# How the Pool engine tracks completion of its per-quarter embedding gathers before continuing with the folds

A Trainium2 kernel in raw Bass, reviewed for correctness before it was run.

## The reference

~~~python
import numpy as np
import jax
import jax.numpy as jnp
def _softmax(x, axis=-1):
    return jax.nn.softmax(x, axis=axis)
def _gelu(x):
    return jax.nn.gelu(x, approximate=True)
def _silu(x):
    return jax.nn.silu(x)
def _sigmoid(x):
    return jax.nn.sigmoid(x)
def _layernorm(x, axis=-1, eps=1e-05):
    m = jnp.mean(x, axis=axis, keepdims=True)
    v = jnp.var(x, axis=axis, keepdims=True)
    return (x - m) / jnp.sqrt(v + eps)
def _scatter_add(tgt, idx, src, axis=0):
    return tgt.at[idx].add(src)
def _segment_sum(src, seg, n):
    return jax.ops.segment_sum(src, seg, n)
kernel_name = 'mk_dlrm_tower_d1_rec_r8_5aebca'
def setup_inputs(seed: int=0):
    np.random.seed(seed)
    _w = jnp.asarray
    def _rec_inputs():
        import jax
        import jax.numpy as jnp
        _tk = jax.random.key(seed)
        dense_ctx = jax.random.normal(jax.random.fold_in(_tk, 190), (2048, 16), jnp.float32)
        ids = jnp.stack([jax.random.randint(jax.random.fold_in(_tk, 200 + f), (2048,), 0, v, jnp.int32) for f, v in enumerate([1250, 1250, 125000, 125000, 12500, 125000, 125000, 125000, 1250, 12500, 12500, 12500, 12500, 12500, 1000, 1000, 125000, 12500, 1000, 1000, 1250, 12500, 1250, 12500, 12500, 1250, 125000, 125000, 1250, 1250, 12500, 12500, 12500, 125000, 125000, 1250, 125000, 1250, 1250])], axis=1)
        tbl_0 = 0.05 * jax.random.normal(jax.random.fold_in(_tk, 500 + 0), (1250, 16), jnp.float32)
        tbl_1 = 0.05 * jax.random.normal(jax.random.fold_in(_tk, 500 + 1), (1250, 16), jnp.float32)
        tbl_2 = 0.05 * jax.random.normal(jax.random.fold_in(_tk, 500 + 2), (125000, 16), jnp.float32)
        tbl_3 = 0.05 * jax.random.normal(jax.random.fold_in(_tk, 500 + 3), (125000, 16), jnp.float32)
        tbl_4 = 0.05 * jax.random.normal(jax.random.fold_in(_tk, 500 + 4), (12500, 16), jnp.float32)
        tbl_5 = 0.05 * jax.random.normal(jax.random.fold_in(_tk, 500 + 5), (125000, 16), jnp.float32)
        tbl_6 = 0.05 * jax.random.normal(jax.random.fold_in(_tk, 500 + 6), (125000, 16), jnp.float32)
        tbl_7 = 0.05 * jax.random.normal(jax.random.fold_in(_tk, 500 + 7), (125000, 16), jnp.float32)
        tbl_8 = 0.05 * jax.random.normal(jax.random.fold_in(_tk, 500 + 8), (1250, 16), jnp.float32)
        tbl_9 = 0.05 * jax.random.normal(jax.random.fold_in(_tk, 500 + 9), (12500, 16), jnp.float32)
        tbl_10 = 0.05 * jax.random.normal(jax.random.fold_in(_tk, 500 + 10), (12500, 16), jnp.float32)
        tbl_11 = 0.05 * jax.random.normal(jax.random.fold_in(_tk, 500 + 11), (12500, 16), jnp.float32)
        tbl_12 = 0.05 * jax.random.normal(jax.random.fold_in(_tk, 500 + 12), (12500, 16), jnp.float32)
        tbl_13 = 0.05 * jax.random.normal(jax.random.fold_in(_tk, 500 + 13), (12500, 16), jnp.float32)
        tbl_14 = 0.05 * jax.random.normal(jax.random.fold_in(_tk, 500 + 14), (1000, 16), jnp.float32)
        tbl_15 = 0.05 * jax.random.normal(jax.random.fold_in(_tk, 500 + 15), (1000, 16), jnp.float32)
        tbl_16 = 0.05 * jax.random.normal(jax.random.fold_in(_tk, 500 + 16), (125000, 16), jnp.float32)
        tbl_17 = 0.05 * jax.random.normal(jax.random.fold_in(_tk, 500 + 17), (12500, 16), jnp.float32)
        tbl_18 = 0.05 * jax.random.normal(jax.random.fold_in(_tk, 500 + 18), (1000, 16), jnp.float32)
        tbl_19 = 0.05 * jax.random.normal(jax.random.fold_in(_tk, 500 + 19), (1000, 16), jnp.float32)
        tbl_20 = 0.05 * jax.random.normal(jax.random.fold_in(_tk, 500 + 20), (1250, 16), jnp.float32)
        tbl_21 = 0.05 * jax.random.normal(jax.random.fold_in(_tk, 500 + 21), (12500, 16), jnp.float32)
        tbl_22 = 0.05 * jax.random.normal(jax.random.fold_in(_tk, 500 + 22), (1250, 16), jnp.float32)
        tbl_23 = 0.05 * jax.random.normal(jax.random.fold_in(_tk, 500 + 23), (12500, 16), jnp.float32)
        tbl_24 = 0.05 * jax.random.normal(jax.random.fold_in(_tk, 500 + 24), (12500, 16), jnp.float32)
        tbl_25 = 0.05 * jax.random.normal(jax.random.fold_in(_tk, 500 + 25), (1250, 16), jnp.float32)
        tbl_26 = 0.05 * jax.random.normal(jax.random.fold_in(_tk, 500 + 26), (125000, 16), jnp.float32)
        tbl_27 = 0.05 * jax.random.normal(jax.random.fold_in(_tk, 500 + 27), (125000, 16), jnp.float32)
        tbl_28 = 0.05 * jax.random.normal(jax.random.fold_in(_tk, 500 + 28), (1250, 16), jnp.float32)
        tbl_29 = 0.05 * jax.random.normal(jax.random.fold_in(_tk, 500 + 29), (1250, 16), jnp.float32)
        tbl_30 = 0.05 * jax.random.normal(jax.random.fold_in(_tk, 500 + 30), (12500, 16), jnp.float32)
        tbl_31 = 0.05 * jax.random.normal(jax.random.fold_in(_tk, 500 + 31), (12500, 16), jnp.float32)
        tbl_32 = 0.05 * jax.random.normal(jax.random.fold_in(_tk, 500 + 32), (12500, 16), jnp.float32)
        tbl_33 = 0.05 * jax.random.normal(jax.random.fold_in(_tk, 500 + 33), (125000, 16), jnp.float32)
        tbl_34 = 0.05 * jax.random.normal(jax.random.fold_in(_tk, 500 + 34), (125000, 16), jnp.float32)
        tbl_35 = 0.05 * jax.random.normal(jax.random.fold_in(_tk, 500 + 35), (1250, 16), jnp.float32)
        tbl_36 = 0.05 * jax.random.normal(jax.random.fold_in(_tk, 500 + 36), (125000, 16), jnp.float32)
        tbl_37 = 0.05 * jax.random.normal(jax.random.fold_in(_tk, 500 + 37), (1250, 16), jnp.float32)
        tbl_38 = 0.05 * jax.random.normal(jax.random.fold_in(_tk, 500 + 38), (1250, 16), jnp.float32)
        _rk = jax.random.fold_in(_tk, 7)
        W_top1 = 0.0606339 * jax.random.normal(jax.random.fold_in(_tk, 801), (272, 512), jnp.float32)
        W_top2 = 0.0441942 * jax.random.normal(jax.random.fold_in(_tk, 802), (512, 256), jnp.float32)
        W_top3 = 0.0625 * jax.random.normal(jax.random.fold_in(_tk, 803), (256, 1), jnp.float32)
        b_top1 = jnp.zeros((512,), jnp.float32)
        b_top2 = jnp.zeros((256,), jnp.float32)
        return (dense_ctx, ids, tbl_0, tbl_1, tbl_2, tbl_3, tbl_4, tbl_5, tbl_6, tbl_7, tbl_8, tbl_9, tbl_10, tbl_11, tbl_12, tbl_13, tbl_14, tbl_15, tbl_16, tbl_17, tbl_18, tbl_19, tbl_20, tbl_21, tbl_22, tbl_23, tbl_24, tbl_25, tbl_26, tbl_27, tbl_28, tbl_29, tbl_30, tbl_31, tbl_32, tbl_33, tbl_34, tbl_35, tbl_36, tbl_37, tbl_38, W_top1, b_top1, W_top2, b_top2, W_top3)
    dense_ctx, ids, tbl_0, tbl_1, tbl_2, tbl_3, tbl_4, tbl_5, tbl_6, tbl_7, tbl_8, tbl_9, tbl_10, tbl_11, tbl_12, tbl_13, tbl_14, tbl_15, tbl_16, tbl_17, tbl_18, tbl_19, tbl_20, tbl_21, tbl_22, tbl_23, tbl_24, tbl_25, tbl_26, tbl_27, tbl_28, tbl_29, tbl_30, tbl_31, tbl_32, tbl_33, tbl_34, tbl_35, tbl_36, tbl_37, tbl_38, W_top1, b_top1, W_top2, b_top2, W_top3 = _rec_inputs()
    def _L0_rec_setup():
        import jax, jax.numpy as jnp
        import numpy as np
        B, F0, D = (256, 39, 16)
        LAYER_SIZES = [128, 128, 128]
        key = jax.random.key(seed)
        ks = jax.random.split(key, 1 + 2 * len(LAYER_SIZES))
        inputs = jax.random.normal(ks[0], (B, F0, D), dtype=jnp.float32)
        out = {'inputs': inputs}
        field_nums = [F0]
        for i, size in enumerate(LAYER_SIZES):
            fk = field_nums[-1]
            fan_in = F0 * fk
            scale = np.sqrt(2.0 / (fan_in + size)).astype(np.float32)
            out[f'w{i}'] = jax.random.normal(ks[1 + 2 * i], (F0, fk, size), dtype=jnp.float32) * scale
            out[f'b{i}'] = jnp.zeros((size,), dtype=jnp.float32)
            field_nums.append(size // 2)
        return out
    _L0_rec_all = _L0_rec_setup()
    _L0_rec_in = {k: v for k, v in _L0_rec_all.items() if k in ('w0', 'w1', 'w2', 'b0', 'b1', 'b2')}
    del _L0_rec_all
    return {'dense_ctx': dense_ctx, 'ids': ids, 'tbl_0': tbl_0, 'tbl_1': tbl_1, 'tbl_2': tbl_2, 'tbl_3': tbl_3, 'tbl_4': tbl_4, 'tbl_5': tbl_5, 'tbl_6': tbl_6, 'tbl_7': tbl_7, 'tbl_8': tbl_8, 'tbl_9': tbl_9, 'tbl_10': tbl_10, 'tbl_11': tbl_11, 'tbl_12': tbl_12, 'tbl_13': tbl_13, 'tbl_14': tbl_14, 'tbl_15': tbl_15, 'tbl_16': tbl_16, 'tbl_17': tbl_17, 'tbl_18': tbl_18, 'tbl_19': tbl_19, 'tbl_20': tbl_20, 'tbl_21': tbl_21, 'tbl_22': tbl_22, 'tbl_23': tbl_23, 'tbl_24': tbl_24, 'tbl_25': tbl_25, 'tbl_26': tbl_26, 'tbl_27': tbl_27, 'tbl_28': tbl_28, 'tbl_29': tbl_29, 'tbl_30': tbl_30, 'tbl_31': tbl_31, 'tbl_32': tbl_32, 'tbl_33': tbl_33, 'tbl_34': tbl_34, 'tbl_35': tbl_35, 'tbl_36': tbl_36, 'tbl_37': tbl_37, 'tbl_38': tbl_38, 'W_top1': W_top1, 'b_top1': b_top1, 'W_top2': W_top2, 'b_top2': b_top2, 'W_top3': W_top3, 'L0_rec_w0': _L0_rec_in['w0'], 'L0_rec_w1': _L0_rec_in['w1'], 'L0_rec_w2': _L0_rec_in['w2'], 'L0_rec_b0': _L0_rec_in['b0'], 'L0_rec_b1': _L0_rec_in['b1'], 'L0_rec_b2': _L0_rec_in['b2']}
def reference(dense_ctx, ids, tbl_0, tbl_1, tbl_2, tbl_3, tbl_4, tbl_5, tbl_6, tbl_7, tbl_8, tbl_9, tbl_10, tbl_11, tbl_12, tbl_13, tbl_14, tbl_15, tbl_16, tbl_17, tbl_18, tbl_19, tbl_20, tbl_21, tbl_22, tbl_23, tbl_24, tbl_25, tbl_26, tbl_27, tbl_28, tbl_29, tbl_30, tbl_31, tbl_32, tbl_33, tbl_34, tbl_35, tbl_36, tbl_37, tbl_38, W_top1, b_top1, W_top2, b_top2, W_top3, L0_rec_w0, L0_rec_w1, L0_rec_w2, L0_rec_b0, L0_rec_b1, L0_rec_b2):
    import jax
    import jax.numpy as jnp
    def _L0_rec_ref(inputs, w0, w1, w2, b0, b1, b2):
        import jax, jax.numpy as jnp
        import numpy as np
        B, F0, D = (256, 39, 16)
        LAYER_SIZES = [128, 128, 128]
        x0 = inputs
        xk = inputs
        params = [(w0, b0), (w1, b1), (w2, b2)]
        n_layers = len(params)
        direct = []
        for idx, (W, b) in enumerate(params):
            z = jnp.einsum('bhd,bkd,hks->bsd', x0, xk, W) + b[None, :, None]
            z = jax.nn.relu(z)
            if idx != n_layers - 1:
                half = z.shape[1] // 2
                xk = z[:, :half, :]
                direct.append(z[:, half:, :])
            else:
                direct.append(z)
        logit = jnp.sum(jnp.concatenate(direct, axis=1), axis=-1)
        return logit
    e = jnp.stack([tbl_0[ids[:, 0]], tbl_1[ids[:, 1]], tbl_2[ids[:, 2]], tbl_3[ids[:, 3]], tbl_4[ids[:, 4]], tbl_5[ids[:, 5]], tbl_6[ids[:, 6]], tbl_7[ids[:, 7]], tbl_8[ids[:, 8]], tbl_9[ids[:, 9]], tbl_10[ids[:, 10]], tbl_11[ids[:, 11]], tbl_12[ids[:, 12]], tbl_13[ids[:, 13]], tbl_14[ids[:, 14]], tbl_15[ids[:, 15]], tbl_16[ids[:, 16]], tbl_17[ids[:, 17]], tbl_18[ids[:, 18]], tbl_19[ids[:, 19]], tbl_20[ids[:, 20]], tbl_21[ids[:, 21]], tbl_22[ids[:, 22]], tbl_23[ids[:, 23]], tbl_24[ids[:, 24]], tbl_25[ids[:, 25]], tbl_26[ids[:, 26]], tbl_27[ids[:, 27]], tbl_28[ids[:, 28]], tbl_29[ids[:, 29]], tbl_30[ids[:, 30]], tbl_31[ids[:, 31]], tbl_32[ids[:, 32]], tbl_33[ids[:, 33]], tbl_34[ids[:, 34]], tbl_35[ids[:, 35]], tbl_36[ids[:, 36]], tbl_37[ids[:, 37]], tbl_38[ids[:, 38]]], axis=1)
    z = _L0_rec_ref(e, L0_rec_w0, L0_rec_w1, L0_rec_w2, L0_rec_b0, L0_rec_b1, L0_rec_b2)
    z = z.reshape(z.shape[0], -1)
    h = jnp.concatenate([z, dense_ctx], axis=1)
    h = jnp.maximum(h @ W_top1 + b_top1, 0.0)
    h = jnp.maximum(h @ W_top2 + b_top2, 0.0)
    y = h @ W_top3
    return y
_drawn_inputs = setup_inputs
def setup_inputs(seed=0):
    import zlib
    import numpy as np
    out = dict(_drawn_inputs(seed))
    spreads = {'b_top1': (0.0, 2.0),
     'b_top2': (0.0, 2.0),
     'L0_rec_b0': (0.0, 0.346),
     'L0_rec_b1': (0.0, 0.527),
     'L0_rec_b2': (0.0, 0.8)}
    factors = {'tbl_0': 8.0,
     'tbl_1': 8.0,
     'tbl_2': 8.0,
     'tbl_3': 8.0,
     'tbl_4': 8.0,
     'tbl_5': 8.0,
     'tbl_6': 8.0,
     'tbl_7': 8.0,
     'tbl_8': 8.0,
     'tbl_9': 8.0,
     'tbl_10': 8.0,
     'tbl_11': 8.0,
     'tbl_12': 8.0,
     'tbl_13': 8.0,
     'tbl_14': 8.0,
     'tbl_15': 8.0,
     'tbl_16': 8.0,
     'tbl_17': 8.0,
     'tbl_18': 8.0,
     'tbl_19': 8.0,
     'tbl_20': 8.0,
     'tbl_21': 8.0,
     'tbl_22': 8.0,
     'tbl_23': 8.0,
     'tbl_24': 8.0,
     'tbl_25': 8.0,
     'tbl_26': 8.0,
     'tbl_27': 8.0,
     'tbl_28': 8.0,
     'tbl_29': 8.0,
     'tbl_30': 8.0,
     'tbl_31': 8.0,
     'tbl_32': 8.0,
     'tbl_33': 8.0,
     'tbl_34': 8.0,
     'tbl_35': 8.0,
     'tbl_36': 8.0,
     'tbl_37': 8.0,
     'tbl_38': 8.0,
     'L0_rec_w0': 8.0,
     'L0_rec_w1': 6.219,
     'L0_rec_w2': 4.701,
     'dense_ctx': 8.0}
    for name, (base, spread) in spreads.items():
        noise = np.random.default_rng([zlib.crc32(name.encode()), seed]).standard_normal(out[name].shape)
        drawn = base * np.exp(spread * noise) if base else spread * noise
        out[name] = jnp.asarray(drawn.astype(out[name].dtype))
    for name, factor in factors.items():
        out[name] = (out[name] * factor).astype(out[name].dtype)
    return out
~~~

## The kernel before

This version failed with a data race:

~~~text
RaceCondition: Serialization hazard (Pool instruction with Q7 core 4 reading SBUF partitions 64-79 then Pool instruction with Q7 core 0 reading SBUF partitions 64-79): the earlier instruction completes at semaphore $106 >= 832 and engine Pool has only waited for $106 >= 624 when the current instruction issues; two Q7 cores both reading, or both writing, the same 16 SBUF partitions at the same time can corrupt data and hang the Pool engine (seen on trn2 hardware). Make the Pool engine wait for the earlier instruction's completion before it issues the current one.
Earlier instruction:
I-341 :  PL DMACopy out=[dt.float32@emb_set+192:[[624, 128], [1, 16]]] in=[dt.float32@tbl_12_in_set:[[16, 12500], [1, 16]], dt.int32@idx_set+12:[[39, 128], [1, 1]], R[Pool_last_index_339]] queue=qPoolDynamic mode=Copy oob_is_err=True cce_op=AluOpType.bypass single_packet=False ant_dge_precooked=False  update:S[gathered]+=16 update:S[gather_issued]++1
Current instruction:
I-369 :  PL TensorTensor wait:S[z_read]>=R[Pool_tmp_366] out=[dt.float32@half_set+16384:[[256, 64], [1, 256]]] in=[dt.float32@direct_set+98816:[[1536, 64], [1, 256]], dt.float32@direct_set+99072:[[1536, 64], [1, 256]]] op=AluOpType.add  update:S[folds]++1
~~~

~~~python
import concourse.bass as bass
from concourse import mybir
from contextlib import ExitStack
F32 = mybir.dt.float32
F32R = mybir.dt.float32r
I32 = mybir.dt.int32
ALU = mybir.AluOpType
ACT = mybir.ActivationFunctionType
BATCH, NF, D, S, K1 = 2048, 39, 16, 128, 64
DENSE, H1, H2 = 16, 512, 256
TB = 128
TILES = BATCH // TB
DC = 4
CPT = D // DC
N = DC * TB
R2 = 2 * NF
NO = 3
R0 = NO * NF
T0 = 7
LAST0 = 2 * NF
T1 = 20
P1, P0, P2 = 10, 4, 10
STEPS = P1 + P0 + P2
L1, L0, L2 = 0, P1, P1 + P0
SPLIT = set()
SEL_AHEAD, COPY_AHEAD = 6, 4
SEL_AHEAD0 = 2
RING = 4
AUX_T, AUX_B = 2, 6
COPY_T, COPY_B = 6, 9
RELU0_AT = 17
SPL = sorted(SPLIT)
NS = len(SPL)
PLAIN = [k for k in range(STEPS) if k not in SPLIT and not L0 <= k < L2]
SELS = P1 + P0
CREDIT = 1
FOLD_CREDIT = 9
def step_no(c, k, last=False):
    return P0 + STEPS * c + k - (P0 if last and k >= L2 else 0)
def splits_to(c, k):
    return NS * c + sum(1 for s in SPL if s <= k)
def group_no(c, layer, last=False):
    return 3 * c + {1: 1, 0: 2, 2: 2 if last else 3}[layer]
PT = dict(step=STEPS * CPT, split=NS * CPT, group=3 * CPT, sel=SELS * CPT, copy=P1 * CPT, aux=2 * CPT)
def build(nc, ids, tables, sel_d, w0a_d, w0b_d, w1_d, w2_d, b_d, dense_d, wt1_d, bt1_d, wt2_d, bt2_d, wt3_d, out):
    ctx = ExitStack()
    with ctx:
        def sb(name, shape, dt=F32):
            return ctx.enter_context(nc.sbuf_tensor(name, shape, dt))
        def pb(name, shape):
            return ctx.enter_context(nc.psum_tensor(name, shape, F32))
        def sem(name):
            return ctx.enter_context(nc.semaphore(name))
        ids_sb = sb("ids_sb", [TB, TILES, NF], I32)
        idx = sb("idx", [TB, NF], I32)
        emb = sb("emb", [TB, NF, D])
        emb2 = sb("emb2", [TB, D, 2, NF])
        x2 = sb("x2", [R2, 2, N], F32R)
        sel = sb("sel", [R2, T0 + 1 + T1, 128], F32R)
        base = sb("base", [R0, N])
        xb = sb("xb", [128, T1, N])
        xk1 = sb("xk1", [128, N])
        xk2 = sb("xk2", [128, N])
        P = sb("P", [128, RING, 2, N])
        Ph = sb("Ph", [128, RING if NS else 1, 2, N if NS else 2], F32R)
        Pl = sb("Pl", [128, RING if NS else 1, 2, N if NS else 2], F32R)
        w0 = sb("w0", [R0, T0, S])
        wp = sb("wp", [128, len(PLAIN), 2, S])
        wh = sb("wh", [128, max(NS, 1), 2, S], F32R)
        wl = sb("wl", [128, max(NS, 1), 2, S], F32R)
        bias = sb("bias", [S, 3])
        direct = sb("direct", [128, 3, DC, TB])
        half = sb("half", [128, 2, TB])
        feat = sb("feat", [128, 2, BATCH])
        ident = sb("ident", [128, 128])
        wt1 = sb("wt1", [128, 2, H1])
        wt1d = sb("wt1d", [DENSE, H1])
        wt2 = sb("wt2", [128, H1 // 128, H2])
        wt3 = sb("wt3", [128, H2 // 128])
        bt1 = sb("bt1", [128, H1 // 128])
        bt2 = sb("bt2", [128, H2 // 128])
        y_sb = sb("y_sb", [1, BATCH])
        xflat = xb[:, :, :].rearrange("p t n -> p (t n)")
        n_sel = (T0 + 1 + T1) * 128
        sel_st = xflat[0:R2, 0:n_sel].rearrange("p (t m) -> p t m", m=128)
        w0b_st = xflat[0:R0, n_sel:n_sel + T0 * S].rearrange("p (t m) -> p t m", m=S)
        o = n_sel + T0 * S
        w_st = xflat[:, o:o + max(NS, 1) * 2 * S].rearrange("p (q j m) -> p q j m", j=2, m=S)
        h1 = xb[:, 0:8, :].rearrange("p (u m) n -> p u m n", u=2)
        h2 = xb[:, 8:12, :].rearrange("p (u m) n -> p u m n", u=2)
        dense = xb[0:DENSE, 12:16, :].rearrange("p t n -> p (t n)")
        xb_ps = pb("xb_ps", [128, 2, 2, N])
        z_ps = pb("z_ps", [128, 2, N])
        aux_ps = pb("aux_ps", [128, N])
        ids_in = sem("ids_in")
        weights_in = sem("weights_in")
        weights_act = sem("weights_act")
        weights_ready = sem("weights_ready")
        idx_ready = sem("idx_ready")
        gather_issued = sem("gather_issued")
        gathered = sem("gathered")
        high_done = sem("high_done")
        emb2_ready = sem("emb2_ready")
        aux_ready = sem("aux_ready")
        aux_copied = sem("aux_copied")
        sel_ready = sem("sel_ready")
        xb_copied = sem("xb_copied")
        products = sem("products")
        rounded = sem("rounded")
        low_ready = sem("low_ready")
        steps_done = sem("steps_done")
        xk1_ready = sem("xk1_ready")
        xk2_ready = sem("xk2_ready")
        z_read = sem("z_read")
        folds = sem("folds")
        dense_in = sem("dense_in")
        m1_ready = sem("m1_ready")
        m1_read = sem("m1_read")
        m2_ready = sem("m2_ready")
        m2_read = sem("m2_read")
        m3_ready = sem("m3_ready")
        m3_read = sem("m3_read")
        out_done = sem("out_done")
        settled = sem("settled")
        block = ctx.enter_context(nc.Block())
        w12 = {1: w1_d, 2: w2_d}
        def dram_pair(k):
            layer, p = (1, k) if k < L0 else (2, k - L2)
            return w12[layer][:, 2 * p:2 * p + 2, :]
        n_loads = 4 + len(PLAIN) + NS + 6
        @block.sync
        def _(sp):
            sp.dma_start(ids_sb[:, :, :], ids.rearrange("(t p) f -> p t f", p=TB)).then_inc(ids_in, 16)
            sp.dma_start(sel_st, sel_d).then_inc(weights_in, 16)
            sp.dma_start(w0[:, :, :], w0a_d).then_inc(weights_in, 16)
            sp.dma_start(w0b_st, w0b_d).then_inc(weights_in, 16)
            sp.dma_start(bias[:, :], b_d).then_inc(weights_in, 16)
            for q, k in enumerate(SPL):
                sp.dma_start(w_st[:, q], dram_pair(k)).then_inc(weights_in, 16)
            for q, k in enumerate(PLAIN):
                sp.dma_start(wp[:, q], dram_pair(k)).then_inc(weights_in, 16)
            sp.dma_start(wt1[:, :, :], wt1_d[0:256, :].rearrange("(t p) n -> p t n", p=128)).then_inc(weights_in, 16)
            sp.dma_start(wt1d[:, :], wt1_d[256:272, :]).then_inc(weights_in, 16)
            sp.dma_start(wt2[:, :, :], wt2_d.rearrange("(t p) n -> p t n", p=128)).then_inc(weights_in, 16)
            sp.dma_start(wt3[:, :], wt3_d).then_inc(weights_in, 16)
            sp.dma_start(bt1[:, :], bt1_d).then_inc(weights_in, 16)
            sp.dma_start(bt2[:, :], bt2_d).then_inc(weights_in, 16)
            sp.wait_ge(products, CREDIT + TILES * PT["step"])
            sp.dma_start(dense, dense_d).then_inc(dense_in, 16)
            sp.wait_ge(m3_read, BATCH // N)
            sp.dma_start(out.rearrange("(a n) o -> a (n o)", a=1), y_sb[:, :]).then_inc(out_done, 16)
            sp.wait_ge(out_done, 16)
        @block.gpsimd
        def _(pool):
            for layer in range(3):
                pool.memset(direct[:, layer], 0.0).then_inc(folds, 3)
            pool.memset(ident[:, :], 0.0).then_inc(idx_ready, 1)
            pool.wait_ge(idx_ready, 1)
            pool.affine_select(out=ident[:, :], in_=ident[:, :], compare_op=ALU.not_equal, fill=1.0, base=0,
                               pattern=[[-1, 128]], channel_multiplier=1).then_inc(idx_ready, 1)
            pool.wait_ge(ids_in, 16)
            def settle():
                pool.sem_inc(settled, 1)
            def pick_ids(T):
                settle()
                pool.tensor_copy(idx[:, :], ids_sb[:, bass.ds(T, 1), :].rearrange("p a f -> p (a f)"))\
                    .then_inc(idx_ready, 1)
                pool.wait_ge(idx_ready, T + 3)
                settle()
            def gather(f):
                pool.indirect_dma_start(emb[:, f, :], None, tables[f],
                                        bass.IndirectOffsetOnAxis(ap=idx[:, f:f + 1], axis=0),
                                        engine_sem=gather_issued).then_inc(gathered, 16)
            def split_emb(T):
                pool.wait_ge(gathered, (T + 1) * (16 * NF))
                settle()
                src = emb[:, :, :].rearrange("p f d -> p d f")
                pool.tensor_copy(emb2[:, :, 0, :].bitcast(F32R), src).then_inc(high_done, 1)
                pool.wait_ge(high_done, T + 1)
                pool.tensor_tensor(emb2[:, :, 1, :].bitcast(F32R), src, emb2[:, :, 0, :], ALU.subtract)\
                    .then_inc(emb2_ready, 1)
            def fold(n, layer, T, q):
                rows, col = {0: (slice(0, K1), 0), 1: (slice(K1, S), 0), 2: (slice(0, S), 1)}[layer]
                pool.wait_ge(z_read, n + 1)
                r = direct[rows, layer]
                h = half[rows]
                f = feat[rows, col, bass.ds(T * TB, TB)]
                pool.tensor_tensor(h, r[:, 0:2], r[:, 2:4], ALU.add).then_inc(folds, 1)
                pool.wait_ge(folds, FOLD_CREDIT + 3 * n + 1)
                settle()
                if q == 0:
                    pool.tensor_tensor(f, h[:, 0], h[:, 1], ALU.add).then_inc(folds, 2)
                else:
                    pool.tensor_tensor(f, f, h[:, 0], ALU.add).then_inc(folds, 1)
                    pool.wait_ge(folds, FOLD_CREDIT + 3 * n + 2)
                    settle()
                    pool.tensor_tensor(f, f, h[:, 1], ALU.add).then_inc(folds, 1)
                pool.wait_ge(folds, FOLD_CREDIT + 3 * n + 3)
                settle()
            pick_ids(0)
            for f in range(NF):
                gather(f)
            split_emb(0)
            fold(0, 0, 0, 0)
            def tile(T, last):
                if not last:
                    pool.wait_ge(emb2_ready, T + 1)
                    pick_ids(T + 1)
                for c in range(CPT):
                    end = last and c == CPT - 1
                    G = T * PT["group"]
                    fold(G + group_no(c, 1), 1, T, c)
                    if not end:
                        fold(G + group_no(c, 0), 0, T + (c + 1) // CPT, (c + 1) % CPT)
                    if not last and c < 3:
                        for f in range(13 * c, 13 * c + 13):
                            gather(f)
                        pool.wait_ge(gather_issued, NF * (T + 1) + 13 * (c + 1))
                    if not last and c == 2:
                        pool.wait_ge(aux_ready, T * PT["aux"] + 2 * c + 3)
                        split_emb(T + 1)
                    fold(G + group_no(c, 2, end), 2, T, c)
            with pool.Fori(0, TILES - 1) as T:
                tile(T, False)
            tile(TILES - 1, True)
        @block.scalar
        def _(act):
            act.wait_ge(weights_in, 16 * n_loads)
            act.activation(sel[:, :, :], sel_st, ACT.Copy).then_inc(weights_act, 1)
            if NS:
                act.activation(wh[:, :, :, :], w_st, ACT.Copy).then_inc(weights_act, 1)
            def copy_aux(number, dst, rows):
                act.wait_ge(aux_ready, number + 1)
                act.activation(dst, aux_ps[0:rows, :], ACT.Copy).then_inc(aux_copied, 1)
            def copy_xb(T, c, p):
                act.wait_ge(sel_ready, T * PT["sel"] + P0 + SELS * c + p + 1)
                act.activation(xb[:, 2 * p:2 * p + 2, :], xb_ps[:, (P0 + SELS * c + p) % 2], ACT.Copy)\
                    .then_inc(xb_copied, 1)
            def relu(T, c, layer, last=False):
                n = group_no(c, layer, last) if c >= 0 else 0
                end = {1: L0, 0: L2, 2: STEPS}[layer] - 1
                z = z_ps[:, n % 2]
                act.wait_ge(steps_done, T * PT["step"] + step_no(c, end, last) + 1 if c >= 0 else P0)
                lo, hi = slice(0, K1), slice(K1, S)
                b = bias[:, layer:layer + 1]
                if layer < 2:
                    xk, ready = ((xk1, xk1_ready), (xk2, xk2_ready))[layer]
                    act.activation(xk[lo, :], z[lo], ACT.Relu, bias=b[lo])
                    act.activation(xk[hi, :], z[lo], ACT.Relu, bias=b[lo]).then_inc(ready, 1)
                rows_in = slice(0, S) if layer == 2 else hi
                rows_out = (lo, hi, slice(0, S))[layer]
                n = T * PT["group"] + n
                if c >= 0:
                    act.wait_ge(folds, FOLD_CREDIT + 3 * (n - (2 if layer == 0 else 3)) + 1)
                else:
                    act.wait_ge(folds, FOLD_CREDIT)
                act.activation(direct[rows_out, layer].rearrange("p d b -> p (d b)"), z[rows_in], ACT.Relu,
                               bias=b[rows_in]).then_inc(z_read, 1)
            copy_aux(0, x2[:, 0, :], R2)
            copy_aux(1, base[:, :], R0)
            act.wait_ge(weights_ready, 1 + bool(NS))
            for p in range(COPY_AHEAD):
                copy_xb(0, 0, p)
            relu(0, -1, 0)
            def tile(T, last):
                for c in range(CPT):
                    end = last and c == CPT - 1
                    for k in range(STEPS):
                        if end and L0 <= k < L2:
                            continue
                        if k + COPY_AHEAD < P1:
                            p = k + COPY_AHEAD
                            act.wait_ge(products, T * PT["step"] + step_no(c - 1, L2 + p) + 1 + CREDIT)
                            copy_xb(T, c, p)
                        if k + COPY_AHEAD >= STEPS and not end:
                            p = k + COPY_AHEAD - STEPS
                            act.wait_ge(products, T * PT["step"] + step_no(c, L2 + p) + 1 + CREDIT)
                            copy_xb(T, c + 1, p)
                        if k == COPY_T and not end:
                            copy_aux(T * PT["aux"] + 2 * c + 2, x2[:, (c + 1) % 2, :], R2)
                        if k == COPY_B and not end:
                            copy_aux(T * PT["aux"] + 2 * c + 3, base[:, :], R0)
                        if k in SPLIT:
                            s = step_no(c, k, end)
                            act.wait_ge(products, T * PT["step"] + s + 1 + CREDIT)
                            act.activation(Ph[:, s % RING], P[:, s % RING], ACT.Copy).then_inc(rounded, 1)
                        if k == L0 - 1:
                            relu(T, c, 1, end)
                        if k == RELU0_AT and not end:
                            relu(T, c, 0)
                        if k == STEPS - 1:
                            relu(T, c, 2, end)
            with act.Fori(0, TILES - 1) as T:
                tile(T, False)
            tile(TILES - 1, True)
            for s in range(BATCH // N + 2):
                if s < BATCH // N:
                    for m in range(H1 // 128):
                        act.wait_ge(m1_ready, 4 * s + m + 1)
                        if s >= 2:
                            act.wait_ge(m2_ready, 2 * (s - 1))
                        act.activation(h1[:, s % 2, m, :], xb_ps[:, m // 2, m % 2, :], ACT.Relu,
                                       bias=bt1[:, m:m + 1]).then_inc(m1_read, 1)
                if 1 <= s <= BATCH // N:
                    for m in range(H2 // 128):
                        act.wait_ge(m2_ready, 2 * (s - 1) + m + 1)
                        if s >= 3:
                            act.wait_ge(m3_ready, s - 2)
                        act.activation(h2[:, (s - 1) % 2, m, :], z_ps[:, m, :], ACT.Relu,
                                       bias=bt2[:, m:m + 1]).then_inc(m2_read, 1)
                if s >= 2:
                    act.wait_ge(m3_ready, s - 1)
                    act.activation(y_sb[0:1, (s - 2) * N:(s - 1) * N], aux_ps[0:1, :], ACT.Copy).then_inc(m3_read, 1)
        @block.vector
        def _(dve):
            dve.memset(half[:, 0, 0:1], 0.0).then_inc(products, CREDIT)
            dve.wait_ge(weights_in, 16 * n_loads)
            dve.tensor_tensor(w0[:, :, :], w0[:, :, :], w0b_st, ALU.add).then_inc(weights_ready, 1)
            if NS:
                dve.wait_ge(weights_act, 2)
                dve.tensor_tensor(wl[:, :, :, :], w_st, wh[:, :, :, :], ALU.subtract).then_inc(weights_ready, 1)
            def product(s, T, k, c):
                out_ = P[:, s % RING]
                if k < L0:
                    dve.wait_ge(xb_copied, T * PT["copy"] + P1 * c + k + 1)
                    a, b, rows = xb[:, 2 * k:2 * k + 2, :], xk1, 128
                elif k < L2:
                    j = k - L0
                    if c < 0:
                        dve.wait_ge(sel_ready, j + 1)
                        a = xb_ps[:, j % 2]
                    else:
                        dve.wait_ge(sel_ready, T * PT["sel"] + P0 + SELS * c + P1 + j + 1)
                        a = xb_ps[:, (P0 + SELS * c + P1 + j) % 2]
                    b, rows = base, R0
                else:
                    a, b, rows = xb[:, 2 * (k - L2):2 * (k - L2) + 2, :], xk2, 128
                n = 2
                if k == L2 - 1:
                    rows, n = LAST0, 1
                dve.tensor_tensor(out_[0:rows, 0:n], a[0:rows, 0:n],
                                  b[0:rows, :].unsqueeze(1).broadcast_to([rows, n, N]), ALU.mult)\
                    .then_inc(products, 1)
            dve.wait_ge(aux_copied, 2)
            for j in range(P0):
                product(j, 0, L0 + j, -1)
            def tile(T, last):
                for c in range(CPT):
                    end = last and c == CPT - 1
                    for k in range(STEPS):
                        if end and L0 <= k < L2:
                            continue
                        s = step_no(c, k, end)
                        if k == L1:
                            dve.wait_ge(xk1_ready, T * CPT + c + 1)
                        if k == L0:
                            dve.wait_ge(aux_copied, T * PT["aux"] + 2 * c + 4)
                        if k == L2:
                            dve.wait_ge(xk2_ready, T * CPT + c + 1)
                        dve.wait_ge(steps_done, T * PT["step"] + s - RING + 1)
                        product(s, T, k, c)
                        if k - 1 in SPLIT:
                            r = s - 1 if not (end and k == L2) else s - 1
                            dve.wait_ge(rounded, T * PT["split"] + splits_to(c, k - 1))
                            dve.tensor_tensor(Pl[:, r % RING], P[:, r % RING], Ph[:, r % RING], ALU.subtract)\
                                .then_inc(low_ready, 1)
            with dve.Fori(0, TILES - 1) as T:
                tile(T, False)
            tile(TILES - 1, True)
        @block.tensor
        def _(pe):
            def select(number, which, tiles, rows, wait):
                if wait:
                    pe.wait_ge(*wait)
                for j, t in enumerate(tiles):
                    m = pe.matmul(xb_ps[0:rows, number % 2, j, :], sel[:, t, 0:rows], which, start=True, stop=True)
                m.then_inc(sel_ready, 1)
            def tiles0(j):
                return [2 * j, 2 * j + 1] if j < P0 - 1 else [2 * j]
            def transposes(c, quarter):
                for d in range(DC):
                    m = pe.transpose(aux_ps[0:R2, d * TB:(d + 1) * TB],
                                     emb2[:, quarter * DC + d, :, :].rearrange("p a f -> p (a f)"), ident[:, :])
                m.then_inc(aux_ready, 1)
            def base_rows(slot):
                pe.matmul(aux_ps[0:R0, :], sel[:, T0, 0:R0], x2[:, slot, :], start=True, stop=True)\
                    .then_inc(aux_ready, 1)
            def contract0(s, j, z):
                for i, t in enumerate(tiles0(j)):
                    rows = LAST0 if t == T0 - 1 else R0
                    m = pe.matmul(z, w0[0:rows, t, :], P[0:rows, s % RING, i, :], start=t == 0, stop=t == T0 - 1)
                m.then_inc(steps_done, 1)
            pe.wait_ge(idx_ready, 2)
            pe.wait_ge(emb2_ready, 1)
            transposes(-1, 0)
            pe.wait_ge(weights_act, 1 + bool(NS))
            pe.wait_ge(weights_ready, 1 + bool(NS))
            pe.wait_ge(weights_in, 16 * n_loads)
            pe.wait_ge(aux_copied, 1)
            base_rows(0)
            for j in range(P0):
                if j < 2:
                    select(j, x2[:, 0, :], tiles0(j), R0, None)
            for j in range(P0):
                pe.wait_ge(products, CREDIT + j + 1)
                contract0(j, j, z_ps[:, 0, :])
                if j + 2 < P0:
                    select(j + 2, x2[:, 0, :], tiles0(j + 2), R0, None)
            for p in range(SEL_AHEAD):
                wait = (products, CREDIT + p + 3) if p < 2 else (xb_copied, p - 1)
                select(P0 + p, x2[:, 0, :], [T0 + 1 + 2 * p, T0 + 2 + 2 * p], 128, wait)
            def tile(T, last):
                for c in range(CPT):
                    end = last and c == CPT - 1
                    def select1(cc, p):
                        if p < 2:
                            wait = (products, T * PT["step"] + step_no(cc - 1, L0 + P0 - 2 + p) + 1 + CREDIT)
                        else:
                            wait = (xb_copied, T * PT["copy"] + P1 * cc + p - 1)
                        select(P0 + SELS * cc + p, x2[:, cc % 2, :], [T0 + 1 + 2 * p, T0 + 2 + 2 * p], 128, wait)
                    for k in range(STEPS):
                        if end and L0 <= k < L2:
                            continue
                        if k + SEL_AHEAD < P1:
                            select1(c, k + SEL_AHEAD)
                        if k + SEL_AHEAD >= STEPS and not end:
                            select1(c + 1, k + SEL_AHEAD - STEPS)
                        if L0 <= k + SEL_AHEAD0 < L2 and not end:
                            j = k + SEL_AHEAD0 - L0
                            if j < 2:
                                wait = (xb_copied, T * PT["copy"] + P1 * c + P1 - 1 + j)
                            else:
                                wait = (products, T * PT["step"] + step_no(c, L0 + j - 2) + 1 + CREDIT)
                            select(P0 + SELS * c + P1 + j, x2[:, (c + 1) % 2, :], tiles0(j), R0, wait)
                        if k == AUX_T and not end:
                            pe.wait_ge(emb2_ready, T + 1 + (c + 1) // CPT)
                            pe.wait_ge(aux_copied, T * PT["aux"] + 2 * c + 2)
                            transposes(c, (c + 1) % CPT)
                        if k == AUX_B and not end:
                            pe.wait_ge(aux_copied, T * PT["aux"] + 2 * c + 3)
                            base_rows((c + 1) % 2)
                        layer = 1 if k < L0 else 0 if k < L2 else 2
                        n = group_no(c, layer, end)
                        z = z_ps[:, n % 2, :]
                        s = step_no(c, k, end)
                        first = k in (L1, L0, L2)
                        if first:
                            pe.wait_ge(z_read, T * PT["group"] + n - 1)
                        if layer == 0:
                            pe.wait_ge(products, T * PT["step"] + s + 1 + CREDIT)
                            contract0(s, k - L0, z)
                            continue
                        final = k in (L0 - 1, STEPS - 1)
                        if k not in SPLIT:
                            pe.wait_ge(products, T * PT["step"] + s + 1 + CREDIT)
                            for j in range(2):
                                m = pe.matmul(z, wp[:, PLAIN.index(k), j, :], P[:, s % RING, j, :],
                                              start=first and j == 0, stop=final and j == 1)
                        else:
                            q = SPL.index(k)
                            pe.wait_ge(rounded, T * PT["split"] + splits_to(c, k))
                            for j in range(2):
                                for i, w in enumerate((wh, wl)):
                                    pe.matmul(z, w[:, q, j, :], Ph[:, s % RING, j, :],
                                              start=first and i + j == 0, stop=False)
                            pe.wait_ge(low_ready, T * PT["split"] + splits_to(c, k))
                            for j in range(2):
                                m = pe.matmul(z, wh[:, q, j, :], Pl[:, s % RING, j, :], start=False,
                                              stop=final and j == 1)
                        m.then_inc(steps_done, 1)
            with pe.Fori(0, TILES - 1) as T:
                tile(T, False)
            tile(TILES - 1, True)
            groups = TILES * PT["group"]
            pe.wait_ge(z_read, groups)
            pe.wait_ge(folds, FOLD_CREDIT + 3 * groups)
            for s in range(BATCH // N + 2):
                if s < BATCH // N:
                    cols = slice(s * N, (s + 1) * N)
                    for m in range(H1 // 128):
                        if s:
                            pe.wait_ge(m1_read, 4 * (s - 1) + m + 1)
                        o_ = xb_ps[:, m // 2, m % 2, :]
                        for t in range(2):
                            pe.matmul(o_, wt1[:, t, m * 128:(m + 1) * 128], feat[:, t, cols], start=t == 0, stop=False)
                        if s == 0 and m == 0:
                            pe.wait_ge(dense_in, 16)
                        pe.matmul(o_, wt1d[:, m * 128:(m + 1) * 128], dense[:, cols], start=False, stop=True)\
                            .then_inc(m1_ready, 1)
                if 1 <= s <= BATCH // N:
                    pe.wait_ge(m1_read, 4 * s)
                    for m in range(H2 // 128):
                        if s >= 2:
                            pe.wait_ge(m2_read, 2 * (s - 2) + m + 1)
                        for t in range(H1 // 128):
                            i = pe.matmul(z_ps[:, m, :], wt2[:, t, m * 128:(m + 1) * 128], h1[:, (s - 1) % 2, t, :],
                                          start=t == 0, stop=t == H1 // 128 - 1)
                        i.then_inc(m2_ready, 1)
                if s >= 2:
                    pe.wait_ge(m2_read, 2 * (s - 1))
                    if s >= 3:
                        pe.wait_ge(m3_read, s - 2)
                    for t in range(H2 // 128):
                        i = pe.matmul(aux_ps[0:1, :], wt3[:, t:t + 1], h2[:, (s - 2) % 2, t, :],
                                      start=t == 0, stop=t == H2 // 128 - 1)
                    i.then_inc(m3_ready, 1)
def kernel(**inputs):
    import numpy as np
    import concourse.bacc as bacc
    from concourse.bass_utils import run_bass_kernel_spmd
    a = {k: np.ascontiguousarray(v) for k, v in inputs.items()}
    sel = np.zeros((2, NF, T0 + 1 + T1, 128), np.float32)
    for t in range(T0 + 1):
        for r in range(NO):
            offset = NO * t + r if t < T0 else 0
            for i in range(NF):
                sel[:, (i + offset) % NF, t, r * NF + i] = 1
    for t in range(T1):
        for j in range(2):
            sel[:, min(2 * t + j, NF - 1), T0 + 1 + t, j * K1:(j + 1) * K1] = 1
    w = a["L0_rec_w0"]
    w0a = np.zeros((NO, NF, T0, S), w.dtype)
    w0b = np.zeros((NO, NF, T0, S), w.dtype)
    i = np.arange(NF)
    for t in range(T0):
        for r in range(NO):
            offset = NO * t + r
            if offset <= NF // 2:
                w0a[r, :, t] = w[i, (i + offset) % NF]
                if offset:
                    w0b[r, :, t] = w[(i + offset) % NF, i]
    def tiled(w):
        p = np.zeros((2 * T1, K1, S), w.dtype)
        p[:NF] = w
        return np.ascontiguousarray(p.reshape(T1, 2 * K1, S).transpose(1, 0, 2))
    arrays = {
        "ids": a["ids"],
        "sel": sel.reshape(R2, T0 + 1 + T1, 128),
        "w0a": w0a.reshape(R0, T0, S), "w0b": w0b.reshape(R0, T0, S),
        "w1": tiled(a["L0_rec_w1"]), "w2": tiled(a["L0_rec_w2"]),
        "b": np.ascontiguousarray(np.stack([a["L0_rec_b0"], a["L0_rec_b1"], a["L0_rec_b2"]], axis=1)),
        "dense": np.ascontiguousarray(a["dense_ctx"].T),
        "wt1": a["W_top1"], "bt1": np.ascontiguousarray(a["b_top1"].reshape(H1 // 128, 128).T),
        "wt2": a["W_top2"], "bt2": np.ascontiguousarray(a["b_top2"].reshape(H2 // 128, 128).T),
        "wt3": np.ascontiguousarray(a["W_top3"].reshape(H2 // 128, 128).T),
    }
    for f in range(NF):
        arrays[f"tbl_{f}"] = a[f"tbl_{f}"]
    nc = bacc.Bacc("TRN2", target_bir_lowering=False, num_devices=1)
    ap = {k: nc.dram_tensor(f"{k}_in", v.shape, mybir.dt.from_np(v.dtype), kind="ExternalInput").ap()
          for k, v in arrays.items()}
    out = nc.dram_tensor("y_out", (BATCH, 1), F32, kind="ExternalOutput").ap()
    build(nc, ap["ids"], [ap[f"tbl_{f}"] for f in range(NF)], ap["sel"], ap["w0a"], ap["w0b"], ap["w1"], ap["w2"],
          ap["b"], ap["dense"], ap["wt1"], ap["bt1"], ap["wt2"], ap["bt2"], ap["wt3"], out)
    return run_bass_kernel_spmd(nc, [{f"{k}_in": v for k, v in arrays.items()}], core_ids=[0]).results[0]["y_out"]
~~~

## The change

The Pool engine prefetches the next batch tile's embeddings in three groups of 13 indirect gathers, placed between the reductions ("folds") of the CIN outputs. The simulator had objected that a fold on partitions 64-127 could run while a gather was still reading its indices through other Q7 cores. This version drops the separate issue semaphore. After each group Pool now waits for full DMA completion on `gathered`, so the index reads are finished before the next fold uses the same partitions through different cores.

~~~diff
--- before.py
+++ after.py
@@ -96,9 +96,8 @@
         weights_in = sem("weights_in")
         weights_act = sem("weights_act")
         weights_ready = sem("weights_ready")
         idx_ready = sem("idx_ready")
-        gather_issued = sem("gather_issued")
         gathered = sem("gathered")
         high_done = sem("high_done")
         emb2_ready = sem("emb2_ready")
         aux_ready = sem("aux_ready")
@@ -168,10 +167,9 @@
                 pool.wait_ge(idx_ready, T + 3)
                 settle()
             def gather(f):
                 pool.indirect_dma_start(emb[:, f, :], None, tables[f],
-                                        bass.IndirectOffsetOnAxis(ap=idx[:, f:f + 1], axis=0),
-                                        engine_sem=gather_issued).then_inc(gathered, 16)
+                                        bass.IndirectOffsetOnAxis(ap=idx[:, f:f + 1], axis=0)).then_inc(gathered, 16)
             def split_emb(T):
                 pool.wait_ge(gathered, (T + 1) * (16 * NF))
                 settle()
                 src = emb[:, :, :].rearrange("p f d -> p d f")
@@ -214,9 +212,9 @@
                         fold(G + group_no(c, 0), 0, T + (c + 1) // CPT, (c + 1) % CPT)
                     if not last and c < 3:
                         for f in range(13 * c, 13 * c + 13):
                             gather(f)
-                        pool.wait_ge(gather_issued, NF * (T + 1) + 13 * (c + 1))
+                        pool.wait_ge(gathered, 16 * (NF * (T + 1) + 13 * (c + 1)))
                     if not last and c == 2:
                         pool.wait_ge(aux_ready, T * PT["aux"] + 2 * c + 3)
                         split_emb(T + 1)
                     fold(G + group_no(c, 2, end), 2, T, c)
~~~

## The check

The check is the build for the chip, then a run in the instruction-level simulator with its race detector on. The run must end, and the outputs must be finite and agree with the reference within bounds. The ways it can end:

A. it passes
B. a data race: two accesses to the same memory (SBUF, PSUM or DRAM) that nothing orders, a PSUM bank conflict among them
C. a semaphore race: a wait that different increments can meet, or an increment or clear that is not ordered with a wait and can change what the wait sees
D. deadlock or hang: instructions wait on each other for ever, whether the build finds the cycle, the simulator stops, or the run times out
E. NaN or inf turns up in an output or on the way
F. wrong values: finite, but they differ from the reference by more than the check allows
G. a read of memory that was never written or still holds another tile's data, or an access out of bounds
H. the build refuses the kernel: no space, an operand or instruction that the hardware rules do not allow, or a check of the builder such as low-precision accumulation
I. the chip stops the program with an error

## The review, before the run

**The changed wait.** After quarter `c` of tile `T`, Pool has issued 39 + 39T + 13(c+1) gathers, each adding 16. The line `pool.wait_ge(gathered, 16 * (NF * (T + 1) + 13 * (c + 1)))` asks for exactly that total. At T=0, c=0 it is 832, the value named in the old report. At T=14, c=2 it is 9984, the final total. No partial count of several DMAs in flight can satisfy it. The gathers wait on nothing later, so no cycle forms. No use of `gather_issued` remains.

**Gather, then fold on rows 64-127.** The layer 2 fold follows the wait on native cores, and the next layer 1 fold comes after it. The old hazard is closed for c=0, 1 and 2.

**`idx` and `emb` reuse.** `pick_ids(T + 1)` comes after `split_emb(T)` has waited for all gathers of that tile. New gathers write `emb` only after `wait_ge(emb2_ready, T + 1)`, so the low-part subtract has finished reading. `emb2` is rewritten only after `aux_ready` reaches 8T+7, which is the transposes of quarter 3. All safe.

**`split_emb` in c=2, then the layer 1 fold in c=3.** Pool does not wait directly on `emb2_ready >= T+2` here. The GPSIMD page of the Trainium skill says that consecutive Pool instructions are no barrier between cores. Two indirect orderings exist:
- The layer 2 fold runs on all cores after the subtract, and Pool waits for it.
- The c=3 `z_read` wait depends on ACT, then on PE step 9. PE passed `emb2_ready >= T+2` at `AUX_T`.

This is probably accepted, with some doubt.

**`z_ps` slots.** PE waits `z_read >= n - 1` before group n, so the read of group n-2 is done. Safe, including the last tile.

**`direct`: ACT writes, Pool's first fold add reads.** The guard is `FOLD_CREDIT + 3 * (n - (2 if layer == 0 else 3)) + 1`.
- Layer 1: the previous use is group n-3. Correct, also across tiles.
- Layer 0: it waits for group n-2, which is at or after the previous use. Correct.
- Layer 2, normal: n = 3c+3 and the previous use is n-3. Correct.
- Layer 2 at the end (last tile, c=3): layer 0 is skipped and `group_no` returns 3·3+2 = 11, so n = 180+11 = 191. The previous layer 2 fold is c=2, group 180+9 = 189, which is n-2. ACT waits only for group 188, the layer 0 fold.

In numbers, ACT waits for folds >= 9+3·188+1 = 574. The add of fold 189 that reads `direct[:, 2]` completes at 9+3·189+1 = 577.

**Whether anything else orders that pair.**
- ACT's other waits there are `steps_done`, `products` and `sel_ready`. Its previous `folds` wait, in the c=3 layer 1 relu (n=190), was for group 187.
- DVE waits on no Pool semaphore in the tiles. PE's last news of Pool is `emb2_ready` 16, from tile 14.
- Fold 189 starts only after ACT's own `z_read` increment 190, so it runs beside c=3.

ACT's write of `direct[:, 2]` for group 191 is therefore unordered against Pool's read for group 189. In time Pool should win by many steps, so values would probably be right. An order-based race detector should still object. The old run stopped in tile 0 and never reached this place.

**Other checks.** `half` is initialised by DVE and then written by Pool, ordered through products, steps and `z_read`. The tail waits for `z_read` 192 and `folds` 585, so `feat` is complete. Products total 1536 plus the credit, matching the dense load's wait. PSUM takes seven banks. Numerics and layouts are untouched by the edit.

The least trusted place is the final layer 2 `relu` with `last=True`, where the `folds` guard uses distance 3 although the group numbering has closed up to 2.

Chances: A 13%, B 78%, C 2%, D 2%, E 1%, F 2%, G 1%, H 1%, I 0%.

Forecast: B.

## The result

The version failed with a data race.

~~~text
RaceCondition: Single-core race (core 0)
WRITE(direct) without proper synchronization with prior op READ(direct) which is Pool instruction #1202, but this WRITE is only synchronized with Pool instructions through #1199.
Prior Instruction I-728 :  PL TensorTensor wait:S[z_read]>=190 out=[dt.float32@half_set:[[256, 128], [1, 256]]] in=[dt.float32@direct_set+1024:[[1536, 128], [1, 256]], dt.float32@direct_set+1280:[[1536, 128], [1, 256]]] op=AluOpType.add  update:S[folds]++1
Current Instruction I-1386 : ACT Activation wait:S[folds]>=574 out=[dt.float32@direct_set+1024:[[1536, 128], [1, 512]]] in=[dt.float32@z_ps_set+512:[[1024, 128], [1, 512]], dt.float32@bias_set+2:[[3, 128], [1, 1]], 1, 0] func=ActivationFunctionType.Relu  update:S[z_read]++1
~~~

## The repair

A later version passed the same check. Against the failing version:

~~~diff
--- before.py
+++ after.py
@@ -249,7 +249,7 @@
                 rows_out = (lo, hi, slice(0, S))[layer]
                 n = T * PT["group"] + n
                 if c >= 0:
-                    act.wait_ge(folds, FOLD_CREDIT + 3 * (n - (2 if layer == 0 else 3)) + 1)
+                    act.wait_ge(folds, FOLD_CREDIT + 3 * (n - (2 if layer == 0 or (last and layer == 2) else 3)) + 1)
                 else:
                     act.wait_ge(folds, FOLD_CREDIT)
                 act.activation(direct[rows_out, layer].rearrange("p d b -> p (d b)"), z[rows_in], ACT.Relu,
~~~

## Why

The fault is in ACT's `relu`, in a line that the edit did not touch: `act.wait_ge(folds, FOLD_CREDIT + 3 * (n - (2 if layer == 0 else 3)) + 1)`. ACT is about to overwrite `direct[rows_out, layer]`. The line must therefore wait until Pool's fold of that layer's previous group has read it.

Pool raises `folds` by three in all per group after a credit of 9. The first add of group m brings the count to 9 + 3m + 1. That add, `pool.tensor_tensor(h, r[:, 0:2], r[:, 2:4], ALU.add)`, is the only one that reads `direct`, so its count is the right target if m is the previous use.

For layer 2 the line assumes the previous use is three groups back. In the regular schedule it is, because `group_no` gives 3c + 3. In the last quarter of the last tile layer 0 is skipped and `group_no` uses `2 if last else 3`. With T = 15:

- c = 2: layer 1 is 187, layer 0 is 188, layer 2 is 189.
- c = 3: layer 1 is 190, layer 2 is 191.

Group 191's previous layer 2 use is 189, which is two back. The line subtracts 3 and waits for group 188: 9 + 564 + 1 = 574. Fold 189's reading add completes at 577.

The message shows exactly these operations. The earlier one is a Pool add with `wait:S[z_read]>=190`, the first add of fold 189, reading `direct_set+1024` on 128 partitions. That offset is layer 2, since each layer holds 4 × 128 = 512 elements. The current one is an ACT activation with `wait:S[folds]>=574`, writing `direct_set+1024`. It reads `z_ps_set+512`, which is slot 191 % 2 = 1.

The numbers #1199 and #1202 also fit. Count 574 is reached by fold 188's first add. Fold 188 has q = 3 and so two more adds, and the next add is fold 189's first: three steps on, if of the instructions in this stretch only the adds are numbered.

Nothing else orders the pair. ACT's previous wait on `folds`, for group 190, targeted group 187. DVE waits on no Pool semaphore inside the tiles, and PE's last one, `emb2_ready` at 16, was raised in the trip T = 14.

The repair uses 2 when `last and layer == 2`. Inside `relu`, `last` receives `end`, so only group 191 changes. It now waits for 9 + 567 + 1 = 577, which only fold 189's first add can reach, because fold 188 ends at 576. This is a true ordering, so it cures the fault and does not merely silence the check. It adds no cycle: fold 189 needs `z_read` at 190, which ACT raised when it read group 189, before this wait.

The edit under review did not cause the race. The old message wanted `$106 >= 832` while Pool had waited only for 624. The new wait asks for 16 × (39 + 13) = 832 at T = 0, c = 0, and that report no longer appears. The repaired version keeps that wait and passes. The wrong distance was already in the version before, whose run stopped in an earlier place.

The evidence does not show whether any value was wrong in the failing version, since the checker stopped the run at the access.

## On a chip

The code leaves the chip free to do harm: if Pool lagged, fold 189 would mix group 191's values into quarter 2's sums and corrupt layer 2's features in the last tile. In practice the ten layer 2 steps of the last quarter lie between `z_read` reaching 190 and ACT's write, so Pool would very probably read first; not run on a chip. That rests on the code, and on the Trainium skill's big-picture architecture page, which says engines run in parallel and unsynchronized access to the same memory is a real hazard.

## The review in hindsight

The review was right, in letter, place and numbers. The deciding step was checking the guard's fixed distance separately for each layer and for the irregular end. It worked out that group 191 follows layer 2's group 189, "which is n-2", and that "ACT waits only for group 188". The values 574 and 577 followed, and the tool printed 574.

It then closed the other routes by which ACT could know of fold 189: ACT's own earlier `folds` wait, DVE's waits, and PE's last `emb2_ready`. It also noted that the earlier run "stopped in tile 0 and never reached this place", which kept the edit's apparent soundness from settling the forecast.

Its remaining doubt, the `split_emb` subtract against the layer 1 fold at c = 3, was judged "probably accepted". The passing repair, which leaves that code alone, bears this out for the check.

## What to carry to other kernels

When a semaphore target is computed as "group number minus a fixed distance", recompute the distance wherever the schedule skips a group, above all in a peeled last trip whose numbering closes up. List the actual previous user of the buffer there and compare its count with the one waited for. When an edit clears a checker's first report, everything after the old stopping place is still unchecked, so read it to the end of the kernel.
